# A change to a kernel

A Trainium2 kernel in Tile for eight cores. Each change is traced through the code before it is run; then its result is given, and at the end why.

## The inputs

From the reference program:

~~~python
kernel_name = 'mk_macaron_d1_jaxref_r8_4f4652'
~~~

The reference program's inputs, by name, type and shape, before any split over the cores:

~~~text
L0_attn_x: bfloat16 [4, 256, 256]
L0_attn_Wr: bfloat16 [256, 256]
L0_attn_Wk: bfloat16 [256, 256]
L0_attn_Wv: bfloat16 [256, 256]
L0_attn_Wg: bfloat16 [256, 256]
L0_attn_Wo: bfloat16 [256, 256]
L0_attn_time_decay: bfloat16 [16, 16]
L0_attn_time_first: bfloat16 [16, 16]
L0_attn_tm_k: bfloat16 [256]
L0_attn_tm_v: bfloat16 [256]
L0_attn_tm_r: bfloat16 [256]
L0_attn_tm_g: bfloat16 [256]
L0_attn_ln_w: bfloat16 [256]
L0_attn_ln_b: bfloat16 [256]
L0_ffn_gate_weight: bfloat16 [16, 256]
L0_ffn_e_score_correction_bias: bfloat16 [16]
L0_ffn_gate_proj: bfloat16 [16, 176, 256]
L0_ffn_up_proj: bfloat16 [16, 176, 256]
L0_ffn_down_proj: bfloat16 [16, 256, 176]
L0_ffn_shared_gate_w: bfloat16 [352, 256]
L0_ffn_shared_up_w: bfloat16 [352, 256]
L0_ffn_shared_down_w: bfloat16 [256, 352]
~~~

## The kernel

This version passes the check below. Parts that the changes do not touch are left out, as marked.

~~~python
import ml_dtypes
import numpy as np
import concourse.bass as bass
import concourse.tile as tile
from concourse import mybir
from concourse.libnrt import PhysicalAddress, get_dma_mask_from_physical, logical_to_physical_core_id
BF = mybir.dt.bfloat16
HF = mybir.dt.float16
F32 = mybir.dt.float32
I32 = mybir.dt.int32
ALU = mybir.AluOpType
ACT = mybir.ActivationFunctionType
AX = mybir.AxisListType
POOL = mybir.EngineType.Pool
GROUPS = [list(range(8))]
NI = 1584
NCH = 13
def input_shard_spec():
    pair = ("core_a", "core_b")
    return {
        "L0_attn_x": (pair, None, None),
        "L0_attn_Wr": ("hbm", None),
# ... lines 23 to 35 left out
def _route(arm, rank):
    lg = arm.logical
    src = logical_to_physical_core_id(lg, arm.node_id_4, trn_type="TRN2")
    dst = logical_to_physical_core_id(lg - lg % 8 + rank, arm.node_id_4, trn_type="TRN2")
    pa = PhysicalAddress.from_phys(dst)
    return dict(pid=pa.pnc, routing_id=pa.rid, dma_engine_mask=get_dma_mask_from_physical(src, dst))
def _const_f32():
# ... lines 43 to 54 left out
    return c
def _const_b16():
    p = np.arange(128)
    c = np.zeros((128, 4, 128), np.float32)
    c[:, 0] = np.eye(128)
    c[:, 1] = p[:, None] // 16 == p[None, :] // 16
    c[:, 2] = (p[None, :] // 16) % 2 == 0
    c[:, 3] = (p[None, :] // 16) % 2 == 1
    return c.astype(ml_dtypes.bfloat16)
def _const_esel():
    c = np.zeros((16, 2, 128), np.float32)
    for half in range(2):
        for k in range(8):
            c[8 * half + k, half, 16 * k:16 * k + 16] = 1.0
    return c.reshape(16, 256).astype(ml_dtypes.bfloat16)
def kernel(tc, ins, outs):
    nc = tc.nc
    d_cf = nc.inline_tensor(_const_f32(), name="c_f32")
    d_cb = nc.inline_tensor(_const_b16(), name="c_b16")
    d_es = nc.inline_tensor(_const_esel(), name="c_es")
    out = outs[0]
    with (
        tc.tile_pool(name="sb", bufs=1) as sb,
        tc.tile_pool(name="wk", bufs=3) as wk,
        tc.tile_pool(name="ps", bufs=2, space=bass.MemoryType.PSUM) as ps,
        tc.manual_schedule(engines={mybir.EngineType.PE}),
    ):
        def psA(): return ps.tile([128, 512], F32, name="pA", tag="A")
        def psB(): return ps.tile([128, 512], F32, name="pB", tag="B")
        def psT(dt=BF): return ps.tile([128, 1024], dt, name="pT", tag="T")
        def psTf(): return ps.tile([128, 512], F32, name="pTf", tag="T")
        def psY(): return ps.tile([128, 512], F32, name="pY", tag="Y")
        SYNC = mybir.DependencyInfo(mybir.DependencyClass.Sync, mybir.DependencyReason.DATA)
        NOSYNC = mybir.DependencyInfo(mybir.DependencyClass.NoSync, mybir.DependencyReason.DATA)
        def table(name, behind=None):
            t = nc.scalar.preload_act_table_set(name)
            if behind is not None:
                tc.add_manual_dep(t.ins, behind.ins.name, NOSYNC, reason="table order")
            return t
        LOGEXP, SILU = "natural_log_exp_and_others", "silu_and_others"
        table(LOGEXP)
        eps = sb.tile([128, 1], F32, name="eps")
        nc.vector.memset(eps[:], 1e-5)
        x = sb.tile([128, 2, 256], BF, name="x")
        cf = sb.tile([128, 64], F32, name="cf")
        cb16 = sb.tile([128, 4, 128], BF, name="cb16")
        td = sb.tile([128, 2], BF, name="td")
        tdb = sb.tile([128, 128], BF, name="tdb")
        gw = sb.tile([16, 256], BF, name="gw")
        biasb = sb.tile([128, 16], BF, name="biasb")
        gn = sb.tile([128, NCH, 256], BF, name="gn")
        un = sb.tile([128, NCH, 256], BF, name="un")
        dn = sb.tile([128, 2, NI], BF, name="dn")
        nc.sync.dma_start(out=x[:], in_=ins["L0_attn_x"][0].rearrange("(t p) h -> p t h", p=128))
        nc.sync.dma_start(out=cb16[:], in_=d_cb[:])
        nc.scalar.dma_start(out=td[:, 0:1], in_=ins["L0_attn_time_decay"].rearrange("h (d o) -> (h d) o", o=1))
        nc.scalar.dma_start(out=tdb[:], in_=ins["L0_attn_time_decay"].rearrange("h d -> (h d)").partition_broadcast(128))
# ... lines 112 to 122 left out
        nc.sync.dma_start(out=dn[:, :, 1408:1584], in_=ins["L0_ffn_shared_down_w"].rearrange("(r p) i -> p r i", p=128))
        for r in range(2):
            nc.sync.dma_start(out=dn[:, r, 0:1408].rearrange("p (e i) -> p e i", i=176),
                              in_=ins["L0_ffn_down_proj"][:, r * 128:(r + 1) * 128, :].rearrange("e p i -> p e i"))
        es = sb.tile([16, 128], BF, name="es")
        pid = nc.sync.partition_id()
        nc.sync.dma_start(out=es[:], in_=d_es[:, bass.ds(nc.sync.snap((pid % 2) * 128), 128)])
        wn = sb.tile([128, 4, 256], BF, name="wn")
        for n, key in enumerate(("Wr", "Wk", "Wv", "Wg")):
            nc.sync.dma_start(out=wn[:, n, :], in_=ins["L0_attn_" + key][:, :])
        won = sb.tile([128, 2, 128], BF, name="won")
        nc.sync.dma_start(out=won[:], in_=ins["L0_attn_Wo"].rearrange("(r p) c -> p r c", p=128))
        tm = sb.tile([128, 4, 2], BF, name="tm")
# ... lines 136 to 138 left out
        lnw = sb.tile([128, 2, 256], BF, name="lnw")
        nc.sync.dma_start(out=lnw[:, 0, :], in_=ins["L0_attn_ln_w"][:].partition_broadcast(128))
        nc.sync.dma_start(out=lnw[:, 1, :], in_=ins["L0_attn_ln_b"][:].partition_broadcast(128))
        identb = cb16[:, 0, :]
        bob = cb16[:, 1, :]
        warm_w = sb.tile([128, 128], HF, name="warm_w")
        warm_x = sb.tile([128, 512], HF, name="warm_x")
        nc.vector.memset(warm_w[:], 0.0)
        nc.vector.memset(warm_x[:], 0.0)
        fin = sb.tile([128, 2, 8, 256], HF, name="fin")
        recv1 = sb.tile([128, 2, 256], HF, name="recv1")
        recv2 = sb.tile([128, 2, 256], HF, name="recv2")
        nc.gpsimd.memset(fin[:], 0.0)
        def warm(n, after):
            P = psTf()
            for k in range(n):
                m = nc.tensor.matmul(P[:, 0:512], warm_w[:], warm_x[:], start=True, stop=True)
                if k == 0 and after is not None:
                    tc.add_manual_dep(m.ins, after.ins.name, SYNC, reason="filler")
        warm(5, None)
        def evac(on_dve, dst, src):
            if on_dve:
                nc.vector.tensor_copy(dst, src)
            else:
                nc.scalar.copy(dst, src)
        def ln_tile(src):
            st = wk.tile([128, 6], F32, name="st", bufs=4)
            nc.vector.bn_stats(st[:], src)
            mv = wk.tile([128, 2], F32, name="mv", bufs=4)
            nc.vector.bn_aggr(mv[:], st[:])
            return mv
        def ln_rs(mv, behind=None):
            lg = wk.tile([128, 1], F32, name="lg", bufs=4)
            first = nc.scalar.activation(lg[:], mv[:, 1:2], ACT.Ln, bias=eps[:])
            if behind is not None:
                tc.add_manual_dep(first.ins, behind.ins.name, NOSYNC, reason="table order")
            rs = wk.tile([128, 1], F32, name="rs", bufs=4)
            return rs, nc.scalar.activation(rs[:], lg[:], ACT.Exp, scale=-0.5)
        identh = sb.tile([128, 128], HF, name="identh")
        gT = sb.tile([128, 2, NI], BF, name="gT")
        uT = sb.tile([128, 2, NI], BF, name="uT")
        dT = sb.tile([128, NCH, 256], BF, name="dT")
        def norm_T(src, t, mv, rs, dst, off=0):
            xn = wk.tile([128, 256], HF, name="xn")
            nc.vector.tensor_scalar(xn[:], src, mv[:, 0:1], rs[:], ALU.subtract, ALU.mult)
            pt = psT(HF)
            for c in range(2):
                nc.tensor.transpose(pt[:, c * 128:(c + 1) * 128], xn[:, c * 128:(c + 1) * 128], identh[:])
            nc.vector.tensor_copy(dst[:, :, off + t * 128:off + (t + 1) * 128], pt[:, 0:256].rearrange("p (c k) -> p c k", c=2))
        def routing(pl, scales, tag):
            th = wk.tile([128, 2, 16], F32, name="th")
            if scales is None:
                nc.scalar.activation(th[:].rearrange("p t e -> p (t e)"), pl[:, 0:32], ACT.Tanh, scale=0.5)
            else:
                for t in range(2):
                    nc.scalar.activation(th[:, t, :], pl[:, t * 16:(t + 1) * 16], ACT.Tanh, scale=scales[:, t:t + 1])
            sf = wk.tile([128, 2, 16], F32, name="sf")
            nc.vector.scalar_tensor_tensor(sf[:], th[:], 0.5, biasp[:].unsqueeze(1).broadcast_to([128, 2, 16]),
                                           ALU.mult, ALU.add)
            v = sf[:].rearrange("p t (g a b) -> p (t g) a b", g=4, a=2)
            hi = wk.tile([128, 8, 2], F32, name="hi")
            pr = wk.tile([128, 8, 2], F32, name="pr")
            nc.vector.tensor_tensor(hi[:], v[:, :, :, 0], v[:, :, :, 1], ALU.max)
            nc.vector.tensor_tensor(pr[:], v[:, :, :, 0], v[:, :, :, 1], ALU.add)
            hs = wk.tile([128, 8], F32, name="hs")
            pm = wk.tile([128, 8], F32, name="pm")
            nc.vector.tensor_tensor(hs[:], hi[:, :, 0], hi[:, :, 1], ALU.add)
            nc.vector.tensor_tensor(pm[:], pr[:, :, 0], pr[:, :, 1], ALU.max)
            sc = wk.tile([128, 2, 16], F32, name="sc")
            nc.vector.tensor_scalar(sc[:], th[:], 0.5, 0.5, ALU.mult, ALU.add)
            gs = wk.tile([128, 2, 4], F32, name="gs")
            nc.vector.tensor_tensor(gs[:].rearrange("p t g -> p (t g)"), hs[:], pm[:], ALU.max)
            df = wk.tile([128, 2, 4, 4], F32, name="df")
            nc.vector.tensor_tensor(df[:], gs[:].unsqueeze(2).broadcast_to([128, 2, 4, 4]),
                                    gs[:].unsqueeze(3).broadcast_to([128, 2, 4, 4]), ALU.subtract)
            gt = wk.tile([128, 2, 4, 4], F32, name="gt")
            nc.vector.tensor_tensor(gt[:], df[:], cf[:, 16:48].rearrange("p (t g j) -> p t g j", t=2, g=4), ALU.is_gt)
            rk = wk.tile([128, 2, 4], F32, name="rk")
            nc.vector.tensor_reduce(rk[:], gt[:], AX.X, ALU.add)
            tmp = wk.tile([128, 2, 16], F32, name="tmp")
            nc.vector.scalar_tensor_tensor(tmp[:].rearrange("p t (g k) -> p (t g) k", g=4),
                                           rk[:].rearrange("p t g -> p (t g)").unsqueeze(2).broadcast_to([128, 8, 4]), 1.5,
                                           sf[:].rearrange("p t (g k) -> p (t g) k", g=4), ALU.is_lt, ALU.mult)
            rep = wk.tile([128, 2, 16], F32, name="rep")
            m8 = wk.tile([128, 2, 8], F32, name="m8")
            den = wk.tile([128, 2], F32, name="den")
            ws = wk.tile([128, 2, 16], F32, name="ws")
            for t in range(2):
                nc.vector.max(m8[:, t, :], tmp[:, t, :])
            nc.vector.memset(m8[:, :, 6:8], -3.0e38)
            for t in range(2):
                nc.vector.match_replace(rep[:, t, :], m8[:, t, :], tmp[:, t, :], -1.0e30)
            nc.vector.scalar_tensor_tensor(ws[:], rep[:], -5.0e29, sc[:], ALU.is_lt, ALU.mult)
            nc.vector.tensor_reduce(den[:], ws[:], AX.X, ALU.add)
            de = wk.tile([128, 2], F32, name="de")
            nc.vector.tensor_scalar(de[:], den[:], 1e-20, 0.8, ALU.add, ALU.mult)
            rec = wk.tile([128, 2], F32, name="rec")
            nc.vector.reciprocal(rec[:], de[:])
            cb = sb.tile([128, 2, 16], HF, name="cb" + tag)
            nc.vector.tensor_tensor(cb[:], ws[:], rec[:].unsqueeze(2).broadcast_to([128, 2, 16]), ALU.mult)
            return cb
        def expand_T(cb, tag):
            P = psT(HF)
            for t in range(2):
                nc.tensor.transpose(P[0:16, t * 128:(t + 1) * 128], cb[:, t, :], identh[:])
            cbT = sb.tile([16, 256], HF, name="cbT" + tag)
            nc.vector.tensor_copy(cbT[:], P[0:16, 0:256])
            return cbT
        def expand(cbT, tag):
            P = psTf()
            nc.tensor.matmul(P[:, 0:256], es[:], cbT[:], start=True, stop=True)
            C = sb.tile([128, 256], HF, name="C" + tag)
            nc.scalar.copy(C[:], P[:, 0:256])
            return C
        t1 = sb.tile([128, NCH, 256], HF, name="t1")
        t2 = sb.tile([128, 11, 256], HF, name="t2")
        def rows(c):
            return 48 if c == NCH - 1 else 128
        def gate_up(xT, p, help_dve=False, behind=None, mid=None):
            G, U = psA(), psB()
            cs = list(range(2 * p, min(2 * p + 2, NCH)))
            for dst, wt in ((G, gT), (U, uT)):
                if wt is uT and mid is not None:
                    mid()
                for j, c in enumerate(cs):
                    r = rows(c)
                    for h in range(2):
                        nc.tensor.matmul(dst[0:r, j * 256:(j + 1) * 256], wt[:, h, c * 128:c * 128 + r], xT[:, h, :],
                                         start=h == 0, stop=h == 1)
            r, w = rows(cs[0]), 256 * len(cs)
            dst = t1[0:r, cs[0]:cs[-1] + 1].rearrange("p j k -> p (j k)")
            if help_dve:
                sg = wk.tile([128, 512], HF, name="sgh")
                uu = wk.tile([128, 512], HF, name="uuh")
                nc.scalar.activation(sg[0:r, 0:w], G[0:r, 0:w], ACT.Silu)
                nc.scalar.copy(uu[0:r, 0:w], U[0:r, 0:w])
                nc.vector.tensor_tensor(dst, uu[0:r, 0:w], sg[0:r, 0:w], ALU.mult)
            else:
                sg = wk.tile([128, 512], F32, name="sg")
                m = nc.scalar.activation(sg[0:r, 0:w], G[0:r, 0:w], ACT.Silu)
                if behind is not None:
                    tc.add_manual_dep(m.ins, behind.ins.name, NOSYNC, reason="table order")
                nc.vector.tensor_tensor(dst, U[0:r, 0:w], sg[0:r, 0:w], ALU.mult)
        def down(Y, t, cols=slice(0, 256)):
            k = slice(t * 128, (t + 1) * 128)
            for c in [12] + list(range(12)):
                r = rows(c)
                src = t2 if c < 11 else t1
                m = nc.tensor.matmul(Y[:, cols], src[0:r, c, k], dT[0:r, c, cols], start=c == 12, stop=c == 11)
            return m
        def weigh(C, t, pool=(), chunks=((0, 4), (4, 8), (8, 11))):
            k = slice(t * 128, (t + 1) * 128)
            for c0, c1 in chunks:
                eng = nc.gpsimd if c0 in pool else nc.vector
                eng.tensor_tensor(t2[:, c0:c1, k], t1[:, c0:c1, k], C[:, k].unsqueeze(1).broadcast_to([128, c1 - c0, 128]), ALU.mult)
        def weights_gu(k, n):
            nat, dst = ((gn, gT), (un, uT))[n]
            c0, c1 = 4 * k, min(4 * k + 4, NCH)
            P = psT()
            for h in range(2):
                for c in range(c0, c1):
                    r = rows(c)
                    nc.tensor.transpose(P[:, h * 512 + (c - c0) * 128:h * 512 + (c - c0) * 128 + r],
                                        nat[0:r, c, h * 128:(h + 1) * 128], identb[0:r, 0:r])
            w = min(c1 * 128, NI) - c0 * 128
            evac(n, dst[:, :, c0 * 128:c0 * 128 + w], P[:].rearrange("p (h n) -> p h n", h=2)[:, :, 0:w])
        def weights_d(c0, c1):
            P = psT()
            for c in range(c0, c1):
                for h in range(2):
                    col = (c - c0) * 256 + h * 128
                    src = dn[:, h, c:1408:11] if c < 11 else dn[:, h, 1408 + (c - 11) * 128:1408 + (c - 11) * 128 + rows(c)]
                    nc.tensor.transpose(P[0:rows(c), col:col + 128], src, identb)
            if c0 < 11:
                evac(c0 == 4, dT[:, c0:c1, :], P[:, 0:(c1 - c0) * 256].rearrange("p (c k) -> p c k", k=256))
            else:
                nc.scalar.mul(dT[:, 11, :], P[:, 0:256], 0.5)
                nc.scalar.mul(dT[0:48, 12, :], P[0:48, 256:512], 0.5)
        xTr = sb.tile([128, 2, 256], BF, name="xTr")
        xT = sb.tile([128, 2, 256], HF, name="xTa")
        mvs = [ln_tile(x[:, t, :]) for t in range(2)]
        rst = [ln_rs(mv) for mv in mvs]
        nc.vector.tensor_copy(identh[:], identb)
        weights_gu(0, 0)
        for t in range(2):
            norm_T(x[:, t, :], t, mvs[t], rst[t][0], xT)
        lam = sb.tile([128, 1], F32, name="lam")
        lamb = sb.tile([128, 128], F32, name="lamb")
        wpow = sb.tile([128, 9], F32, name="wpow")
        wtab = sb.tile([128, 128], F32, name="wtab")
        nc.scalar.activation(lam[:], td[:, 0:1], ACT.Exp)
        nc.scalar.activation(lamb[:], tdb[:], ACT.Exp)
        nc.scalar.activation(wpow[:], cf[:, 0:9], ACT.Exp, scale=lam[:])
        lexp = nc.scalar.activation(wtab[:], lamb[:], ACT.Exp, scale=cf[:, 9:10])
        tsilu = table(SILU, lexp)
        for _, lnx in rst:
            tc.add_manual_dep(tsilu.ins, lnx.ins.name, NOSYNC, reason="table order")
        weights_gu(0, 1)
        pt = psT()
# ... lines 338 to 341 left out
        gsum = wk.tile([16, 1], F32, name="gsum")
        nc.vector.tensor_reduce(gsum[:], gw[:], AX.X, ALU.add)
        gm = wk.tile([16, 1], F32, name="gm")
        nc.vector.tensor_scalar(gm[:], gsum[:], 1.0 / 256.0, None, ALU.mult)
        gwc = sb.tile([16, 256], F32, name="gwc")
        nc.vector.tensor_scalar(gwc[:], gw[:], gm[:], None, ALU.subtract)
        ghl = sb.tile([16, 2, 256], BF, name="ghl")
        nc.vector.tensor_copy(ghl[:, 0, :], gwc[:])
        nc.vector.tensor_tensor(ghl[:, 1, :], gwc[:], ghl[:, 0, :], ALU.subtract)
        gwT = sb.tile([128, 3, 2, 16], BF, name="gwT")
        pt = psT()
        for n, src in enumerate((gw[:], ghl[:, 0, :], ghl[:, 1, :])):
# ... lines 354 to 356 left out
        biasp = sb.tile([128, 16], F32, name="biasp")
        nc.gpsimd.tensor_scalar(biasp[:], biasb[:], 0.5, None, ALU.add)
        rh = sb.tile([128, 2], F32, name="rh")
        for t in range(2):
            nc.vector.tensor_scalar(rh[:, t:t + 1], rst[t][0][:], 0.5, None, ALU.mult)
        weights_gu(1, 0)
        weights_gu(1, 1)
        gate_up(xT, 0, behind=tsilu)
# ... lines 365 to 370 left out
        cb = routing(pl, rh, "a")
        weights_gu(2, 0)
        weights_gu(2, 1)
        gate_up(xT, 1)
        weights_gu(3, 0)
        weights_gu(3, 1)
        gate_up(xT, 2)
        gate_up(xT, 3)
        gate_up(xT, 6)
        weights_d(11, 13)
        gate_up(xT, 4)
        weights_d(0, 4)
        gate_up(xT, 5)
        weights_d(4, 8)
        weights_d(8, 11)
        tm32 = sb.tile([128, 4, 2], F32, name="tm32")
        nc.gpsimd.tensor_copy(tm32[:], tm[:])
        wT = sb.tile([128, 4, 2, 128], BF, name="wT")
        wA = sb.tile([128, 4, 2, 128], HF, name="wA")
        wS = sb.tile([128, 4, 2, 128], HF, name="wS")
        woT = sb.tile([128, 256], BF, name="woT")
        P = psT()
# ... lines 393 to 398 left out
        P = psT()
# ... lines 400 to 402 left out
        cbT = expand_T(cb, "a")
        C = expand(cbT, "a")
        Y = [psY(), psY()]
        for t in range(2):
            weigh(C, t, pool=(8,))
        down(Y[0], 0)
        last_down = down(Y[1], 1)
        lw = sb.tile([128, 8, 128], HF, name="lw")
        uf = sb.tile([128, 1], F32, name="uf")
# ... lines 412 to 415 left out
        wt2 = sb.tile([128, 2, 128], F32, name="wt2")
        nc.gpsimd.tensor_tensor(wt2[:], wtab[:].unsqueeze(1).broadcast_to([128, 2, 128]), cb16[:, 2:4, :], ALU.mult)
        w8 = sb.tile([128, 16, 18], F32, name="w8")
        nc.gpsimd.memset(w8[:], 0.0)
        nc.gpsimd.tensor_scalar(w8[:, :, 1:17], w8[:, :, 1:17], wpow[:, 8:9], None, ALU.add)
        gsb = sb.tile([128, 2, 16, 18], F32, name="gsb")
        nc.gpsimd.memset(gsb[:], 0.0)
        wp16 = sb.tile([128, 8], HF, name="wp16")
        nc.gpsimd.tensor_copy(wp16[:], wpow[:, 0:8])
        Sx = sb.tile([128, 2, 16, 18], HF, name="Sx")
        snd1 = sb.tile([128, 2, 256], HF, name="snd1")
        snd2 = sb.tile([128, 2, 256], HF, name="snd2")
        snd3 = sb.tile([128, 2, 256], HF, name="snd3")
        x1s = sb.tile([128, 2, 256], F32, name="x1s")
        x2 = sb.tile([128, 2, 256], F32, name="x2")
        with tc.collective(replica_groups=GROUPS, shared_outs=[recv1[:], recv2[:], fin[:]], sems=5) as cc:
            nc.scalar.copy(snd1[:, 0, :], Y[0][:, 0:256])
            ls = nc.scalar.copy(snd1[:, 1, :], Y[1][:, 0:256])
            tl = table(LOGEXP, ls)
            warm(2, last_down)
            for arm in tc.SwitchCoreId([POOL], n=128):
                cc.remote_dma(recv1[:], snd1[:], remote_sem=cc.sems[0], **_route(arm, arm.logical % 8 ^ 1))
            low1 = sb.tile([128, 2, 256], HF, name="low1")
            X1 = [psA(), psB()]
            for t in range(2):
                nc.vector.tensor_tensor(low1[:, t, :], Y[t][:, 0:256], snd1[:, t, :], ALU.subtract)
# ... lines 442 to 444 left out
            cc.wait_inc(cc.sems[0], 16, acquire=[recv1[:]])
            for t in range(2):
                nc.tensor.matmul(X1[t][:, 0:256], identh[:], recv1[:, t, :], start=False, stop=True)
            aT = sb.tile([128, 2, 257], HF, name="aT")
# ... lines 449 to 451 left out
            rst = [ln_rs(mv, tl) for mv in mvs]
            tsilu = table(SILU, rst[1][1])
            tc.add_manual_dep(tsilu.ins, rst[0][1].ins.name, NOSYNC, reason="table order")
            warm(4, None)
            pts = []
            for t in range(2):
                an = wk.tile([128, 256], HF, name="xn")
                nc.vector.tensor_scalar(an[:], X1[t][:, 0:256], mvs[t][:, 0:1], rst[t][0][:], ALU.subtract, ALU.mult)
                pt = psT(HF)
                for c in range(2):
                    nc.tensor.transpose(pt[:, c * 128:(c + 1) * 128], an[:, c * 128:(c + 1) * 128], identh[:])
                pts.append(pt)
            for t in range(2):
                nc.vector.tensor_copy(aT[:, :, 1 + t * 128:129 + t * 128], pts[t][:, 0:256].rearrange("p (c k) -> p c k", c=2))
                if t == 0:
                    nc.vector.tensor_copy(aT[:, :, 0:1], pts[0][:, 0:256].rearrange("p (c k) -> p c k", c=2)[:, :, 1:2])
            for t in range(2):
                nc.scalar.copy(x1s[:, t, :], X1[t][:, 0:256])
            x1b = sb.tile([128, 2, 256], F32, name="x1b")
            srcs = ((0, wS), (1, wA))
            K, V = psA(), [psB(), psB()]
# ... lines 473 to 478 left out
            k2 = sb.tile([128, 2, 2, 128], HF, name="k2")
            vm = [sb.tile([128, 4, 128], HF, name=f"vm{t}") for t in range(2)]
# ... lines 481 to 486 left out
            def project(n):
                Pp = psY()
                for i, (o, wt) in enumerate(srcs):
                    for c in range(2):
                        nc.tensor.matmul(Pp[:, 0:256], wt[:, n, c, :], aT[:, c, o:o + 256], start=i == 0 and c == 0,
                                         stop=i == 1 and c == 1)
                return Pp
            rT = sb.tile([128, 288], HF, name="rT")
            kT = sb.tile([128, 256], HF, name="kT")
            vT = sb.tile([128, 256], HF, name="vT")
            gTt = sb.tile([128, 256], HF, name="gTt")
            nc.gpsimd.memset(rT[:, 256:288], 0.0)
            def by_position(dst, src):
                nc.scalar.copy(dst[:, 0:256].rearrange("p (o c) -> p o c", c=32), src[:, 0:256].rearrange("p (c o) -> p o c", o=8))
# ... lines 501 to 522 left out
            O = psY()
            Ov = O[:, 0:256].rearrange("p (o c) -> p o c", c=32)
            nc.tensor.matmul(O[:, 0:256], warm_w[:], warm_x[:, 0:256], start=True, stop=False)
            rp = sb.tile([128, 8, 32], HF, name="rp")
# ... lines 527 to 529 left out
            for i in range(4):
                w = 256 - 64 * i
                pd = sb.tile([128, 2, w], HF, name=f"pd{i}")
# ... lines 533 to 536 left out
            S2 = sb.tile([128, 2, 2, 16, 18], HF, name="S2")
            def scan(half):
                nc.vector.tensor_tensor_scan(Sx[:, half].rearrange("p j c -> p (j c)"), w8[:].rearrange("p j c -> p (j c)"),
                                             gsb[:, half].rearrange("p j c -> p (j c)"), 0.0, ALU.mult, ALU.add)
            def split_heads(half):
                for par in range(2):
                    nc.vector.tensor_scalar(S2[:, half, par].rearrange("p j c -> p (j c)"),
                                            Sx[:, half].rearrange("p j c -> p (j c)"), cf[:, 48 + par:49 + par], None, ALU.mult)
            def inter(half):
                S2f = S2[:, half].rearrange("p a j c -> p (a j) c")
                for c in range(16):
                    for q in range(4):
                        rows_ = slice(32 * q, 32 * q + 32)
                        nc.tensor.matmul(Ov[rows_, :, 16 * half + c], S2f[rows_, :, c], rp[rows_, :, 16 * half + c],
                                         start=False, stop=False, tile_position=(32 * q, 32 * q))
            def intra(i):
                w = 256 - 64 * i
                Pd = psB() if i % 2 else psA()
                for e in range(2):
                    nc.tensor.matmul(Pd[:, e * w:(e + 1) * w], lw[:, 2 * i + e, :], pds[i][:, e, :], start=True, stop=True)
                return Pd
            def times_v(i, Pd):
                w = 256 - 64 * i
                qd = sb.tile([128, 2, w], HF, name=f"qd{i}")
                src = Pd[:, 0:2 * w].rearrange("p (e k) -> p e k", e=2)
                if i:
                    be = sb.tile([128, 2, w], HF, name=f"be{i}")
                    nc.scalar.copy(be[:], src)
                    src = be[:]
                eng = nc.gpsimd if i > 1 else nc.vector
                eng.tensor_tensor(qd[:], src, vT[:, 0:w].unsqueeze(1).broadcast_to([128, 2, w]), ALU.mult)
                return qd
            def accumulate(i, qd):
                w = 256 - 64 * i
                nc.tensor.matmul(O[:, 64 * i:256], identh[:], qd[:, 0, :], start=False, stop=False)
                nc.tensor.matmul(O[:, 64 * i + 32:256], identh[:], qd[:, 1, 0:w - 32], start=False, stop=i == 3)
# ... lines 573 to 585 left out
            og = sb.tile([128, 256], HF, name="og")
# ... lines 587 to 594 left out
            tl = table(LOGEXP, ls)
            for arm in tc.SwitchCoreId([POOL], n=128):
                cc.remote_dma(recv2[:], snd2[:], remote_sem=cc.sems[1], **_route(arm, arm.logical % 8 ^ 1))
            low2 = sb.tile([128, 2, 256], HF, name="low2")
# ... lines 599 to 605 left out
            cc.wait_inc(cc.sems[1], 16, acquire=[recv2[:]])
            for t in range(2):
                nc.tensor.matmul(Yw[t][:, 0:256], identh[:], recv2[:, t, :], start=False, stop=True)
            st = [wk.tile([128, 6], F32, name="st", bufs=4) for t in range(4)]
            mvs = [wk.tile([128, 2], F32, name="mv", bufs=4) for t in range(4)]
            y2 = sb.tile([128, 2, 256], F32, name="y2")
            def scaled(t):
                nc.vector.scalar_tensor_tensor(y2[:, t, :], Yw[t][:, 0:256], mvs[t][:, 0:1], lnw[:, 0, :], ALU.subtract, ALU.mult)
            def residual(t):
                return nc.vector.scalar_tensor_tensor(x2[:, t, :], y2[:, t, :], rst[t][0][:], x1b[:, t, :], ALU.mult, ALU.add)
# ... lines 616 to 619 left out
            rst = [ln_rs(mvs[t], tl) for t in range(2)]
# ... lines 621 to 632 left out
            xT = sb.tile([128, 2, 256], HF, name="xTd")
            rst = [ln_rs(mv) for mv in mv2]
            tsilu = table(SILU, rst[1][1])
            tc.add_manual_dep(tsilu.ins, rst[0][1].ins.name, NOSYNC, reason="table order")
            pts = []
            for t in range(2):
                xn = wk.tile([128, 256], HF, name="xn")
                nc.vector.tensor_scalar(xn[:], x2[:, t, :], mv2[t][:, 0:1], rst[t][0][:], ALU.subtract, ALU.mult)
                pt = psT(HF)
                for c in range(2):
                    nc.tensor.transpose(pt[:, c * 128:(c + 1) * 128], xn[:, c * 128:(c + 1) * 128], identh[:])
                pts.append(pt)
            for t in range(2):
                nc.vector.tensor_copy(xT[:, :, t * 128:(t + 1) * 128], pts[t][:, 0:256].rearrange("p (c k) -> p c k", c=2))
# ... lines 647 to 654 left out
            def hook_T():
                box["cbT"] = expand_T(cb, "d")
# ... lines 657 to 659 left out
            C = expand(box["cbT"], "d")
# ... lines 661 to 671 left out
            for arm in tc.SwitchCoreId([POOL], n=128):
                me = arm.logical % 8
                for n, (t, cols) in enumerate(parts):
                    cc.remote_dma(fin[:, t, me, cols], snd3[:, t, cols], remote_sem=cc.sems[2 + n], **_route(arm, 0))
                if me == 0:
                    for n, (t, cols) in enumerate(parts):
                        cc.wait_inc(cc.sems[2 + n], 96, acquire=[fin[:, t, :, cols]])
            for n, (t, cols) in enumerate(parts):
                w = cols.stop - cols.start
                ob = sb.tile([128, 4, w], BF, name=f"ob{n}")
# ... lines 682 to 687 left out
~~~

## The check

Each version is built for the chip and then run in the instruction-level simulator with its race detector on. The run must end, and the outputs must be finite and agree with the reference within bounds. A version can fail by a data race, a semaphore race, a deadlock, NaN or inf, wrong values, a read of memory that it has not written, or a refusal by the build. The simulator fills memory that was never written with NaN and refuses most reads of bytes that still belong to an earlier tile. Tile gives a tile its slot at its first write; tiles of one tag take their slots in the order in which the code first writes them, while other ready work may be reordered; a deadlock over slots is found when the kernel is built. The race detector takes semaphore waits and drains, with what follows from them, as order. Queue order serves between TensorE's matmuls and transposes, except in the row-tile case below; on another engine it does not order a compute instruction's write after an earlier compute instruction's read, whatever the distance. It also counts as data races, when nothing orders them, two engines on one PSUM bank and 32-partition quadrant, reads included; two matmuls from different row tiles of one tiling mode into one bank and quadrant; and two Pool instructions in which different Q7 cores both read or both write the same 16 partitions, the cores being counted from each operand's start partition. A wait on an engine's compute instruction covers its earlier compute instructions. Most reads of SBUF or PSUM bytes last written under another tensor's name are refused, padding included.

## Change 1, to the kernel above

~~~diff
--- before.py
+++ after.py
@@ -52,6 +52,7 @@
     c[:, 16:48] = lm.reshape(1, 32)
     for par in range(2):
         c[:, 48 + par] = (tok // 16) % 2 == par
+    c[:, 50] = np.e
     return c
 def _const_b16():
     p = np.arange(128)
@@ -86,15 +87,7 @@
         def psY(): return ps.tile([128, 512], F32, name="pY", tag="Y")
         SYNC = mybir.DependencyInfo(mybir.DependencyClass.Sync, mybir.DependencyReason.DATA)
         NOSYNC = mybir.DependencyInfo(mybir.DependencyClass.NoSync, mybir.DependencyReason.DATA)
-        def table(name, behind=None):
-            t = nc.scalar.preload_act_table_set(name)
-            if behind is not None:
-                tc.add_manual_dep(t.ins, behind.ins.name, NOSYNC, reason="table order")
-            return t
-        LOGEXP, SILU = "natural_log_exp_and_others", "silu_and_others"
-        table(LOGEXP)
-        eps = sb.tile([128, 1], F32, name="eps")
-        nc.vector.memset(eps[:], 1e-5)
+        nc.scalar.preload_act_table_set("silu_and_others")
         x = sb.tile([128, 2, 256], BF, name="x")
         cf = sb.tile([128, 64], F32, name="cf")
         cb16 = sb.tile([128, 4, 128], BF, name="cb16")
@@ -104,11 +97,10 @@
         biasb = sb.tile([128, 16], BF, name="biasb")
         gn = sb.tile([128, NCH, 256], BF, name="gn")
         un = sb.tile([128, NCH, 256], BF, name="un")
-        dn = sb.tile([128, 2, NI], BF, name="dn")
+        dn = sb.tile([128, 8, 2, 176], BF, name="dn")
+        dsn = sb.tile([128, 2, 176], BF, name="dsn")
         nc.sync.dma_start(out=x[:], in_=ins["L0_attn_x"][0].rearrange("(t p) h -> p t h", p=128))
-        nc.sync.dma_start(out=cb16[:], in_=d_cb[:])
-        nc.scalar.dma_start(out=td[:, 0:1], in_=ins["L0_attn_time_decay"].rearrange("h (d o) -> (h d) o", o=1))
-        nc.scalar.dma_start(out=tdb[:], in_=ins["L0_attn_time_decay"].rearrange("h d -> (h d)").partition_broadcast(128))
+        nc.scalar.dma_start(out=cb16[:, 0, :], in_=d_cb[:, 0, :])
         nc.scalar.dma_start(out=gw[:], in_=ins["L0_ffn_gate_weight"][:, :])
         nc.scalar.dma_start(out=cf[:], in_=d_cf[:])
         nc.scalar.dma_start(out=biasb[:], in_=ins["L0_ffn_e_score_correction_bias"][:].partition_broadcast(128))
@@ -120,10 +112,12 @@
         for nat, key in ((gn, "L0_ffn_shared_gate_w"), (un, "L0_ffn_shared_up_w")):
             nc.sync.dma_start(out=nat[:, 11, :], in_=ins[key][0:128, :])
             nc.sync.dma_start(out=nat[0:48, 12, :], in_=ins[key][128:176, :])
-        nc.sync.dma_start(out=dn[:, :, 1408:1584], in_=ins["L0_ffn_shared_down_w"].rearrange("(r p) i -> p r i", p=128))
-        for r in range(2):
-            nc.sync.dma_start(out=dn[:, r, 0:1408].rearrange("p (e i) -> p e i", i=176),
-                              in_=ins["L0_ffn_down_proj"][:, r * 128:(r + 1) * 128, :].rearrange("e p i -> p e i"))
+        nc.sync.dma_start(out=dsn[:], in_=ins["L0_ffn_shared_down_w"].rearrange("(p r) i -> p r i", r=2))
+        for e in range(0, 8, 4):
+            nc.sync.dma_start(out=dn[:, e:e + 4], in_=ins["L0_ffn_down_proj"][e:e + 4].rearrange("e (p r) i -> p e r i", r=2))
+        nc.sync.dma_start(out=td[:, 0:1], in_=ins["L0_attn_time_decay"].rearrange("h (d o) -> (h d) o", o=1))
+        nc.sync.dma_start(out=tdb[:], in_=ins["L0_attn_time_decay"].rearrange("h d -> (h d)").partition_broadcast(128))
+        nc.sync.dma_start(out=cb16[:, 1:4, :], in_=d_cb[:, 1:4, :])
         es = sb.tile([16, 128], BF, name="es")
         pid = nc.sync.partition_id()
         nc.sync.dma_start(out=es[:], in_=d_es[:, bass.ds(nc.sync.snap((pid % 2) * 128), 128)])
@@ -141,6 +135,8 @@
         nc.sync.dma_start(out=lnw[:, 1, :], in_=ins["L0_attn_ln_b"][:].partition_broadcast(128))
         identb = cb16[:, 0, :]
         bob = cb16[:, 1, :]
+        mhalf = sb.tile([128, 1], F32, name="mhalf")
+        nc.vector.memset(mhalf[:], -0.5)
         warm_w = sb.tile([128, 128], HF, name="warm_w")
         warm_x = sb.tile([128, 512], HF, name="warm_x")
         nc.vector.memset(warm_w[:], 0.0)
@@ -148,7 +144,6 @@
         fin = sb.tile([128, 2, 8, 256], HF, name="fin")
         recv1 = sb.tile([128, 2, 256], HF, name="recv1")
         recv2 = sb.tile([128, 2, 256], HF, name="recv2")
-        nc.gpsimd.memset(fin[:], 0.0)
         def warm(n, after):
             P = psTf()
             for k in range(n):
@@ -167,24 +162,28 @@
             mv = wk.tile([128, 2], F32, name="mv", bufs=4)
             nc.vector.bn_aggr(mv[:], st[:])
             return mv
-        def ln_rs(mv, behind=None):
-            lg = wk.tile([128, 1], F32, name="lg", bufs=4)
-            first = nc.scalar.activation(lg[:], mv[:, 1:2], ACT.Ln, bias=eps[:])
-            if behind is not None:
-                tc.add_manual_dep(first.ins, behind.ins.name, NOSYNC, reason="table order")
+        def ln_rs(mv):
             rs = wk.tile([128, 1], F32, name="rs", bufs=4)
-            return rs, nc.scalar.activation(rs[:], lg[:], ACT.Exp, scale=-0.5)
+            ve = wk.tile([128, 1], F32, name="ve", bufs=4)
+            nc.gpsimd.tensor_scalar(ve[:], mv[:, 1:2], 1e-5, None, ALU.add)
+            nc.gpsimd.tensor_tensor(rs[:], ve[:], mhalf[:], ALU.pow)
+            return rs
         identh = sb.tile([128, 128], HF, name="identh")
         gT = sb.tile([128, 2, NI], BF, name="gT")
         uT = sb.tile([128, 2, NI], BF, name="uT")
         dT = sb.tile([128, NCH, 256], BF, name="dT")
-        def norm_T(src, t, mv, rs, dst, off=0):
-            xn = wk.tile([128, 256], HF, name="xn")
-            nc.vector.tensor_scalar(xn[:], src, mv[:, 0:1], rs[:], ALU.subtract, ALU.mult)
-            pt = psT(HF)
-            for c in range(2):
-                nc.tensor.transpose(pt[:, c * 128:(c + 1) * 128], xn[:, c * 128:(c + 1) * 128], identh[:])
-            nc.vector.tensor_copy(dst[:, :, off + t * 128:off + (t + 1) * 128], pt[:, 0:256].rearrange("p (c k) -> p c k", c=2))
+        def norm_T(src, mvs, rst, dst, off=0):
+            pts = []
+            for t in range(2):
+                xn = wk.tile([128, 256], HF, name="xn")
+                nc.vector.tensor_scalar(xn[:], src(t), mvs[t][:, 0:1], rst[t][:], ALU.subtract, ALU.mult)
+                pt = psT(HF)
+                for c in range(2):
+                    nc.tensor.transpose(pt[:, c * 128:(c + 1) * 128], xn[:, c * 128:(c + 1) * 128], identh[:])
+                pts.append(pt)
+            for t in range(2):
+                nc.vector.tensor_copy(dst[:, :, off + t * 128:off + (t + 1) * 128], pts[t][:, 0:256].rearrange("p (c k) -> p c k", c=2))
+            return pts
         def routing(pl, scales, tag):
             th = wk.tile([128, 2, 16], F32, name="th")
             if scales is None:
@@ -254,7 +253,7 @@
         t2 = sb.tile([128, 11, 256], HF, name="t2")
         def rows(c):
             return 48 if c == NCH - 1 else 128
-        def gate_up(xT, p, help_dve=False, behind=None, mid=None):
+        def gate_up(xT, p, help_dve=False, mid=None):
             G, U = psA(), psB()
             cs = list(range(2 * p, min(2 * p + 2, NCH)))
             for dst, wt in ((G, gT), (U, uT)):
@@ -275,9 +274,7 @@
                 nc.vector.tensor_tensor(dst, uu[0:r, 0:w], sg[0:r, 0:w], ALU.mult)
             else:
                 sg = wk.tile([128, 512], F32, name="sg")
-                m = nc.scalar.activation(sg[0:r, 0:w], G[0:r, 0:w], ACT.Silu)
-                if behind is not None:
-                    tc.add_manual_dep(m.ins, behind.ins.name, NOSYNC, reason="table order")
+                nc.scalar.activation(sg[0:r, 0:w], G[0:r, 0:w], ACT.Silu)
                 nc.vector.tensor_tensor(dst, U[0:r, 0:w], sg[0:r, 0:w], ALU.mult)
         def down(Y, t, cols=slice(0, 256)):
             k = slice(t * 128, (t + 1) * 128)
@@ -305,63 +302,55 @@
         def weights_d(c0, c1):
             P = psT()
             for c in range(c0, c1):
-                for h in range(2):
-                    col = (c - c0) * 256 + h * 128
-                    src = dn[:, h, c:1408:11] if c < 11 else dn[:, h, 1408 + (c - 11) * 128:1408 + (c - 11) * 128 + rows(c)]
-                    nc.tensor.transpose(P[0:rows(c), col:col + 128], src, identb)
+                for r in range(2):
+                    col = (c - c0) * 256 + r
+                    n = rows(c)
+                    src = dn[:, :, r, c::11] if c < 11 else dsn[:, r, (c - 11) * 128:(c - 11) * 128 + n]
+                    nc.tensor.transpose(P[0:n, col:col + 256:2], src, identb)
             if c0 < 11:
                 evac(c0 == 4, dT[:, c0:c1, :], P[:, 0:(c1 - c0) * 256].rearrange("p (c k) -> p c k", k=256))
             else:
                 nc.scalar.mul(dT[:, 11, :], P[:, 0:256], 0.5)
                 nc.scalar.mul(dT[0:48, 12, :], P[0:48, 256:512], 0.5)
+        def weigh_pair(C, p):
+            c0, c1 = 2 * p, min(2 * p + 2, 11)
+            nc.vector.tensor_tensor(t2[:, c0:c1, :], t1[:, c0:c1, :], C[:].unsqueeze(1).broadcast_to([128, c1 - c0, 256]), ALU.mult)
+        ffn1_order = tc.manual_schedule(engines={mybir.EngineType.DVE, mybir.EngineType.Activation})
+        ffn1_order.__enter__()
         xTr = sb.tile([128, 2, 256], BF, name="xTr")
         xT = sb.tile([128, 2, 256], HF, name="xTa")
+        gsum = wk.tile([16, 1], F32, name="gsum")
+        gm = wk.tile([16, 1], F32, name="gm")
+        gwc = sb.tile([16, 256], F32, name="gwc")
+        ghl = sb.tile([16, 2, 256], BF, name="ghl")
+        nc.scalar.activation(gwc[:], gw[:], ACT.Copy, accum_out=gsum[:])
+        nc.scalar.mul(gm[:], gsum[:], -1.0 / 256.0)
+        nc.scalar.activation(gwc[:], gw[:], ACT.Identity, bias=gm[:])
+        nc.scalar.copy(ghl[:, 0, :], gwc[:])
         mvs = [ln_tile(x[:, t, :]) for t in range(2)]
         rst = [ln_rs(mv) for mv in mvs]
         nc.vector.tensor_copy(identh[:], identb)
-        weights_gu(0, 0)
-        for t in range(2):
-            norm_T(x[:, t, :], t, mvs[t], rst[t][0], xT)
-        lam = sb.tile([128, 1], F32, name="lam")
-        lamb = sb.tile([128, 128], F32, name="lamb")
-        wpow = sb.tile([128, 9], F32, name="wpow")
-        wtab = sb.tile([128, 128], F32, name="wtab")
-        nc.scalar.activation(lam[:], td[:, 0:1], ACT.Exp)
-        nc.scalar.activation(lamb[:], tdb[:], ACT.Exp)
-        nc.scalar.activation(wpow[:], cf[:, 0:9], ACT.Exp, scale=lam[:])
-        lexp = nc.scalar.activation(wtab[:], lamb[:], ACT.Exp, scale=cf[:, 9:10])
-        tsilu = table(SILU, lexp)
-        for _, lnx in rst:
-            tc.add_manual_dep(tsilu.ins, lnx.ins.name, NOSYNC, reason="table order")
-        weights_gu(0, 1)
         pt = psT()
         for c in range(2):
             for t in range(2):
                 nc.tensor.transpose(pt[:, c * 256 + t * 128:c * 256 + t * 128 + 128], x[:, t, c * 128:(c + 1) * 128], identb)
         nc.scalar.copy(xTr[:].rearrange("p c k -> p (c k)"), pt[:, 0:512])
-        gsum = wk.tile([16, 1], F32, name="gsum")
-        nc.vector.tensor_reduce(gsum[:], gw[:], AX.X, ALU.add)
-        gm = wk.tile([16, 1], F32, name="gm")
-        nc.vector.tensor_scalar(gm[:], gsum[:], 1.0 / 256.0, None, ALU.mult)
-        gwc = sb.tile([16, 256], F32, name="gwc")
-        nc.vector.tensor_scalar(gwc[:], gw[:], gm[:], None, ALU.subtract)
-        ghl = sb.tile([16, 2, 256], BF, name="ghl")
-        nc.vector.tensor_copy(ghl[:, 0, :], gwc[:])
-        nc.vector.tensor_tensor(ghl[:, 1, :], gwc[:], ghl[:, 0, :], ALU.subtract)
+        nc.gpsimd.tensor_tensor(ghl[:, 1, :], gwc[:], ghl[:, 0, :], ALU.subtract)
+        rh = sb.tile([128, 2], F32, name="rh")
+        for t in range(2):
+            nc.gpsimd.tensor_scalar(rh[:, t:t + 1], rst[t][:], 0.5, None, ALU.mult)
+        biasp = sb.tile([128, 16], F32, name="biasp")
+        nc.gpsimd.tensor_scalar(biasp[:], biasb[:], 0.5, None, ALU.add)
+        norm_T(lambda t: x[:, t, :], mvs, rst, xT)
+        weights_gu(0, 0)
+        weights_gu(0, 1)
         gwT = sb.tile([128, 3, 2, 16], BF, name="gwT")
         pt = psT()
         for n, src in enumerate((gw[:], ghl[:, 0, :], ghl[:, 1, :])):
             for c in range(2):
                 nc.tensor.transpose(pt[:, (2 * n + c) * 16:(2 * n + c + 1) * 16], src[:, c * 128:(c + 1) * 128], identb[0:16, 0:16])
         nc.vector.tensor_copy(gwT[:].rearrange("p n c e -> p (n c e)"), pt[:, 0:96])
-        biasp = sb.tile([128, 16], F32, name="biasp")
-        nc.gpsimd.tensor_scalar(biasp[:], biasb[:], 0.5, None, ALU.add)
-        rh = sb.tile([128, 2], F32, name="rh")
-        for t in range(2):
-            nc.vector.tensor_scalar(rh[:, t:t + 1], rst[t][0][:], 0.5, None, ALU.mult)
         weights_gu(1, 0)
-        weights_gu(1, 1)
-        gate_up(xT, 0, behind=tsilu)
         pl = psY()
         for t in range(2):
             for c in range(2):
@@ -369,19 +358,29 @@
                     nc.tensor.matmul(pl[:, t * 16:(t + 1) * 16], xTr[:, c, t * 128:(t + 1) * 128], gwT[:, 1 + n, c, :],
                                      start=c == 0 and n == 0, stop=c == 1 and n == 1)
         cb = routing(pl, rh, "a")
+        weights_gu(1, 1)
+        gate_up(xT, 0)
+        gate_up(xT, 1)
+        cbT = expand_T(cb, "a")
         weights_gu(2, 0)
         weights_gu(2, 1)
-        gate_up(xT, 1)
+        C = expand(cbT, "a")
+        gate_up(xT, 2)
+        weigh_pair(C, 0)
+        weigh_pair(C, 1)
+        gate_up(xT, 3)
         weights_gu(3, 0)
         weights_gu(3, 1)
-        gate_up(xT, 2)
-        gate_up(xT, 3)
-        gate_up(xT, 6)
+        weigh_pair(C, 2)
         weights_d(11, 13)
         gate_up(xT, 4)
+        weigh_pair(C, 3)
         weights_d(0, 4)
+        gate_up(xT, 6)
+        weigh_pair(C, 4)
+        weights_d(4, 8)
         gate_up(xT, 5)
-        weights_d(4, 8)
+        weigh_pair(C, 5)
         weights_d(8, 11)
         tm32 = sb.tile([128, 4, 2], F32, name="tm32")
         nc.gpsimd.tensor_copy(tm32[:], tm[:])
@@ -400,13 +399,25 @@
         for c in range(2):
             nc.tensor.transpose(P[:, c * 128:(c + 1) * 128], won[:, c, :], identb)
         nc.scalar.mul(woT[:], P[:, 0:256], 0.5)
-        cbT = expand_T(cb, "a")
-        C = expand(cbT, "a")
+        snd1 = sb.tile([128, 2, 256], HF, name="snd1")
+        low1 = sb.tile([128, 2, 256], HF, name="low1")
         Y = [psY(), psY()]
         for t in range(2):
-            weigh(C, t, pool=(8,))
-        down(Y[0], 0)
-        last_down = down(Y[1], 1)
+            last_down = down(Y[t], t)
+            ls = nc.scalar.copy(snd1[:, t, :], Y[t][:, 0:256])
+            nc.vector.tensor_tensor(low1[:, t, :], Y[t][:, 0:256], snd1[:, t, :], ALU.subtract)
+        ffn1_order.__exit__(None, None, None)
+        lam = sb.tile([128, 1], F32, name="lam")
+        lamb = sb.tile([128, 128], F32, name="lamb")
+        wpow = sb.tile([128, 9], F32, name="wpow")
+        wtab = sb.tile([128, 128], F32, name="wtab")
+        ecol = cf[:, 50:51]
+        nc.gpsimd.tensor_tensor(lam[:], ecol, td[:, 0:1], ALU.pow)
+        nc.gpsimd.tensor_tensor(lamb[:], ecol.broadcast_to([128, 128]), tdb[:], ALU.pow)
+        nc.gpsimd.tensor_scalar(wpow[:], cf[:, 0:9], lam[:], None, ALU.mult)
+        nc.gpsimd.tensor_tensor(wpow[:], ecol.broadcast_to([128, 9]), wpow[:], ALU.pow)
+        nc.gpsimd.tensor_scalar(wtab[:], lamb[:], cf[:, 9:10], None, ALU.mult)
+        nc.gpsimd.tensor_tensor(wtab[:], ecol.broadcast_to([128, 128]), wtab[:], ALU.pow)
         lw = sb.tile([128, 8, 128], HF, name="lw")
         uf = sb.tile([128, 1], F32, name="uf")
         nc.gpsimd.tensor_copy(uf[:], td[:, 1:2])
@@ -423,48 +434,32 @@
         wp16 = sb.tile([128, 8], HF, name="wp16")
         nc.gpsimd.tensor_copy(wp16[:], wpow[:, 0:8])
         Sx = sb.tile([128, 2, 16, 18], HF, name="Sx")
-        snd1 = sb.tile([128, 2, 256], HF, name="snd1")
+        nc.gpsimd.memset(fin[:], 0.0)
         snd2 = sb.tile([128, 2, 256], HF, name="snd2")
         snd3 = sb.tile([128, 2, 256], HF, name="snd3")
         x1s = sb.tile([128, 2, 256], F32, name="x1s")
         x2 = sb.tile([128, 2, 256], F32, name="x2")
-        with tc.collective(replica_groups=GROUPS, shared_outs=[recv1[:], recv2[:], fin[:]], sems=5) as cc:
-            nc.scalar.copy(snd1[:, 0, :], Y[0][:, 0:256])
-            ls = nc.scalar.copy(snd1[:, 1, :], Y[1][:, 0:256])
-            tl = table(LOGEXP, ls)
+        with tc.collective(replica_groups=GROUPS, shared_outs=[recv1[:], recv2[:], fin[:]], sems=7) as cc:
             warm(2, last_down)
             for arm in tc.SwitchCoreId([POOL], n=128):
-                cc.remote_dma(recv1[:], snd1[:], remote_sem=cc.sems[0], **_route(arm, arm.logical % 8 ^ 1))
-            low1 = sb.tile([128, 2, 256], HF, name="low1")
+                for t in range(2):
+                    cc.remote_dma(recv1[:, t, :], snd1[:, t, :], remote_sem=cc.sems[t], **_route(arm, arm.logical % 8 ^ 1))
             X1 = [psA(), psB()]
             for t in range(2):
-                nc.vector.tensor_tensor(low1[:, t, :], Y[t][:, 0:256], snd1[:, t, :], ALU.subtract)
                 nc.tensor.matmul(X1[t][:, 0:256], identb, x[:, t, :], start=True, stop=False)
                 nc.tensor.matmul(X1[t][:, 0:256], identh[:], snd1[:, t, :], start=False, stop=False)
                 nc.tensor.matmul(X1[t][:, 0:256], identh[:], low1[:, t, :], start=False, stop=False)
-            cc.wait_inc(cc.sems[0], 16, acquire=[recv1[:]])
-            for t in range(2):
+            for t in range(2):
+                cc.wait_inc(cc.sems[t], 16, acquire=[recv1[:, t, :]])
                 nc.tensor.matmul(X1[t][:, 0:256], identh[:], recv1[:, t, :], start=False, stop=True)
             aT = sb.tile([128, 2, 257], HF, name="aT")
             dve_order = tc.manual_schedule(engines={mybir.EngineType.DVE})
             dve_order.__enter__()
             mvs = [ln_tile(X1[t][:, 0:256]) for t in range(2)]
-            rst = [ln_rs(mv, tl) for mv in mvs]
-            tsilu = table(SILU, rst[1][1])
-            tc.add_manual_dep(tsilu.ins, rst[0][1].ins.name, NOSYNC, reason="table order")
+            rst = [ln_rs(mv) for mv in mvs]
             warm(4, None)
-            pts = []
-            for t in range(2):
-                an = wk.tile([128, 256], HF, name="xn")
-                nc.vector.tensor_scalar(an[:], X1[t][:, 0:256], mvs[t][:, 0:1], rst[t][0][:], ALU.subtract, ALU.mult)
-                pt = psT(HF)
-                for c in range(2):
-                    nc.tensor.transpose(pt[:, c * 128:(c + 1) * 128], an[:, c * 128:(c + 1) * 128], identh[:])
-                pts.append(pt)
-            for t in range(2):
-                nc.vector.tensor_copy(aT[:, :, 1 + t * 128:129 + t * 128], pts[t][:, 0:256].rearrange("p (c k) -> p c k", c=2))
-                if t == 0:
-                    nc.vector.tensor_copy(aT[:, :, 0:1], pts[0][:, 0:256].rearrange("p (c k) -> p c k", c=2)[:, :, 1:2])
+            pts = norm_T(lambda t: X1[t][:, 0:256], mvs, rst, aT, 1)
+            nc.vector.tensor_copy(aT[:, :, 0:1], pts[0][:, 0:256].rearrange("p (c k) -> p c k", c=2)[:, :, 1:2])
             for t in range(2):
                 nc.scalar.copy(x1s[:, t, :], X1[t][:, 0:256])
             x1b = sb.tile([128, 2, 256], F32, name="x1b")
@@ -592,9 +587,9 @@
                 nc.tensor.matmul(Pw[t][:, 0:256], og[:, k], woT[:], start=True, stop=True)
             nc.scalar.copy(snd2[:, 0, :], Pw[0][:, 0:256])
             ls = nc.scalar.copy(snd2[:, 1, :], Pw[1][:, 0:256])
-            tl = table(LOGEXP, ls)
             for arm in tc.SwitchCoreId([POOL], n=128):
-                cc.remote_dma(recv2[:], snd2[:], remote_sem=cc.sems[1], **_route(arm, arm.logical % 8 ^ 1))
+                for t in range(2):
+                    cc.remote_dma(recv2[:, t, :], snd2[:, t, :], remote_sem=cc.sems[2 + t], **_route(arm, arm.logical % 8 ^ 1))
             low2 = sb.tile([128, 2, 256], HF, name="low2")
             Yw = [psB(), psB()]
             for t in range(2):
@@ -603,8 +598,8 @@
                 nc.tensor.matmul(Yw[t][:, 0:256], identh[:], low2[:, t, :], start=False, stop=False)
             nc.gpsimd.tensor_tensor(x1b[:], x1s[:], lnw[:, 1:2, :].broadcast_to([128, 2, 256]), ALU.add)
             warm(2, ls)
-            cc.wait_inc(cc.sems[1], 16, acquire=[recv2[:]])
-            for t in range(2):
+            for t in range(2):
+                cc.wait_inc(cc.sems[2 + t], 16, acquire=[recv2[:, t, :]])
                 nc.tensor.matmul(Yw[t][:, 0:256], identh[:], recv2[:, t, :], start=False, stop=True)
             st = [wk.tile([128, 6], F32, name="st", bufs=4) for t in range(4)]
             mvs = [wk.tile([128, 2], F32, name="mv", bufs=4) for t in range(4)]
@@ -612,12 +607,12 @@
             def scaled(t):
                 nc.vector.scalar_tensor_tensor(y2[:, t, :], Yw[t][:, 0:256], mvs[t][:, 0:1], lnw[:, 0, :], ALU.subtract, ALU.mult)
             def residual(t):
-                return nc.vector.scalar_tensor_tensor(x2[:, t, :], y2[:, t, :], rst[t][0][:], x1b[:, t, :], ALU.mult, ALU.add)
+                return nc.vector.scalar_tensor_tensor(x2[:, t, :], y2[:, t, :], rst[t][:], x1b[:, t, :], ALU.mult, ALU.add)
             for t in range(2):
                 nc.vector.bn_stats(st[t][:], Yw[t][:, 0:256])
             for t in range(2):
                 nc.vector.bn_aggr(mvs[t][:], st[t][:])
-            rst = [ln_rs(mvs[t], tl) for t in range(2)]
+            rst = [ln_rs(mvs[t]) for t in range(2)]
             warm(4, None)
             scaled(0)
             l2 = residual(0)
@@ -632,18 +627,7 @@
             warm(4, lag)
             xT = sb.tile([128, 2, 256], HF, name="xTd")
             rst = [ln_rs(mv) for mv in mv2]
-            tsilu = table(SILU, rst[1][1])
-            tc.add_manual_dep(tsilu.ins, rst[0][1].ins.name, NOSYNC, reason="table order")
-            pts = []
-            for t in range(2):
-                xn = wk.tile([128, 256], HF, name="xn")
-                nc.vector.tensor_scalar(xn[:], x2[:, t, :], mv2[t][:, 0:1], rst[t][0][:], ALU.subtract, ALU.mult)
-                pt = psT(HF)
-                for c in range(2):
-                    nc.tensor.transpose(pt[:, c * 128:(c + 1) * 128], xn[:, c * 128:(c + 1) * 128], identh[:])
-                pts.append(pt)
-            for t in range(2):
-                nc.vector.tensor_copy(xT[:, :, t * 128:(t + 1) * 128], pts[t][:, 0:256].rearrange("p (c k) -> p c k", c=2))
+            norm_T(lambda t: x2[:, t, :], mv2, rst, xT)
             dve_order.__exit__(None, None, None)
             pl = psY()
             for t in range(2):
@@ -672,10 +656,10 @@
             for arm in tc.SwitchCoreId([POOL], n=128):
                 me = arm.logical % 8
                 for n, (t, cols) in enumerate(parts):
-                    cc.remote_dma(fin[:, t, me, cols], snd3[:, t, cols], remote_sem=cc.sems[2 + n], **_route(arm, 0))
+                    cc.remote_dma(fin[:, t, me, cols], snd3[:, t, cols], remote_sem=cc.sems[4 + n], **_route(arm, 0))
                 if me == 0:
                     for n, (t, cols) in enumerate(parts):
-                        cc.wait_inc(cc.sems[2 + n], 96, acquire=[fin[:, t, :, cols]])
+                        cc.wait_inc(cc.sems[4 + n], 96, acquire=[fin[:, t, :, cols]])
             for n, (t, cols) in enumerate(parts):
                 w = cols.stop - cols.start
                 ob = sb.tile([128, 4, w], BF, name=f"ob{n}")
~~~

### Trace

1. The diff, in order:
- `_const_f32`: column 50 becomes `np.e`.
- Table helper and `eps` go; one silu table preload stays.
- `dn` becomes [128, 8, 2, 176] and `dsn` [128, 2, 176] is new; their DMAs use rows `(p r)`; small DMAs change order or queue.
- `mhalf` is added; the `fin` memset moves to just before the collective.
- `ln_rs` becomes Pool add and pow; `norm_T` handles both tiles, two tag T slots.
- `gate_up` drops `behind`.
- `weights_d` writes PSUM at column step 2; `weigh_pair` is new.
- FFN1 is reordered under a DVE and Activation manual schedule.
- `lam`, `lamb`, `wpow`, `wtab` move to Pool pow.
- `snd1`, `low1` move before the collective; sends split per t; sems go from 5 to 7.

2. Constants and Pool pow. Does `ecol` read something unwritten? `cf` is 64 wide and loaded whole by `nc.scalar.dma_start(out=cf[:], in_=d_cf[:])`, so column 50 arrives. Most of `_const_f32` is left out, but the new store is the last before `return c`. pow(e, td) is exp(td), pow(e, cf·lam) is the old `wpow`, and `wtab` follows likewise. `mhalf` is memset to -0.5, giving (var+1e-5)^-0.5. All operands are SBUF, as Pool needs; the Trainium skill's rule that GpSimd cannot reach PSUM is met, since `mv` is in SBUF. Chains such as `ve` to `rs` stay on the same partitions, and Tile inserts their waits. The Trainium skill does not say whether Pool takes pow.

3. Router weights. `gsum` is the sum of 256 columns, `gm` is -sum/256, and Identity with bias `gm` gives gw minus mean. `gwc` is written twice on Activation; the second write is the one `ghl` reads. The value matches the old subtraction.

4. DMA of `dn`. For e=0 and e=4 the destination `dn[:, e:e+4]` is [128, 4, 2, 176], and the source view is p, e, r, i. So row 2p+r of expert e lies at `dn[p, e, r, :]`. Bytes per partition: 8·2·176·2 = 5632 plus 704 for `dsn`, equal to the old 6336. `cb16` comes in two DMAs, column 0 and columns 1 to 3, covering all four.

5. FFN1 order and slots. Could tag T (two slots) lock? PE order is warm, xTr tile, two norm tiles, weights tiles. The xTr copy is ahead on Activation; both norm copies precede the DVE evacuation of `weights_gu(0, 1)`. Each later tag T tile has its reader earlier in every fixed queue than the reader of the tile replacing it. `expand_T` follows routing on DVE, and `expand` follows the `cbT` copy. No cycle shows in the printed lines. Tag Y: `pl` is read by routing, then two Y tiles; `down(Y[0])` needs only t1 and t2. Lines 393 to 402 are partly left out.

6. `weigh_pair` coverage. p=0 takes chunks 0,1; p=2 takes 4,5 after `gate_up(xT, 2)`; p=3 takes 6,7; p=4 takes 8,9 after `gate_up(xT, 4)`; p=5 has c0=10, c1=min(12,11)=11, after `gate_up(xT, 5)`. Chunks 11 and 12 remain in t1, and `down` takes t1 for them. `gate_up(xT, 6)` (chunk 12) follows `weights_gu(3, 0)` and `(3, 1)`. All eleven t2 chunks are filled.

7. `low1`: for each t, Activation copies Y[t] into `snd1`, then DVE reads Y[t] and that `snd1`. The data dependence keeps the two bank reads apart.

8. Collective. Semaphores 0,1 serve recv1, 2,3 serve recv2, and `4 + n` serves the last send. Five minus the old two left three parts, so indices 4 to 6 fit in 7. One sender targets each recv half and the wait is 16. The constant 96 for `fin` is unchanged; only its index moved, and the increment rule that makes it is not printed. The `fin` memset still precedes the `with`.

9. Removed table order. Ln and Exp leave the printed code, so the printed Silu, Tanh, Copy and Identity calls need no Ln/Exp switch. Any use of `eps`, `tl` or `tsilu` in left-out lines cannot be seen.

10. `weights_d`. `nc.tensor.transpose(P[0:n, col:col + 256:2], src, identb)` with `psT()` of BF. For c=c0, r=0: columns 0, 2, 4, ... 254; r=1: 1, 3, ... 255. By the written pattern the pair interleaves correctly to 2p+r, and `dn[:, :, r, c::11]` gives 8·16 = 128 rows in the old order e·16+k. For c-c0=3, r=1, col is 769 and the stop 1025, one beyond 1024; the last addressed element is 1023.

11. Does PSUM accept step 2 with two-byte elements from a transpose? The Trainium skill's PSUM page states that a PE transpose of 1- or 2-byte elements writes two slots as one 4-byte word, at the first slot's address, the second taking the other half whatever its own address. First pair, r=0: element 0 to column 0, element 1 to column 1 rather than 2. Second pair starts at column 4: elements 2 and 3 land in 4 and 5. Middle pair 32: columns 128, 129. Last pair 63: columns 252, 253. Columns 2, 3, 6, 7 and so on get nothing.

12. Then r=1 starts at column 1: element 0 goes to column 1, element 1 to column 0, replacing the r=0 word. The next pair at column 5 replaces 4 and 5. So all r=0 data are lost, r=1 data sit swapped, and half the columns keep old bytes. `evac` and the two `nc.scalar.mul` calls copy all 256 columns into `dT`. The old code wrote unit-step runs of 128, an even count, where every pair was an aligned word. No later line rewrites `dT`.

13. `down` multiplies t2 and t1 by this `dT` in both FFNs, so output columns become permuted and partly stale. If stale bytes are tracked as the words actually written, the evacuation would be refused instead; if tracked by the access pattern, the values are simply wrong. That rule is met on every schedule.

14. Weighing: slots, semaphores, chunk coverage and pow arithmetic close. The stepped two-byte transpose remains, and wrong values are the forecast. What keeps the doubt open is whether the simulator applies the word-pair rule; written by the bare access pattern, the result would be right.

Verdict before the run: it gives wrong values (chance of passing: 42 in 100).

### Result

The version was refused by the build.

~~~text
AssertionError: matmul: the stationary operand (lhsT) lowers to [[2816, 128], [352, 8], [11, 16]], which must be a [K, M] pattern with exactly one free dimension (got 3 dims including the partition dim); slice or rearrange lhsT so its free dims merge (the compiler back end: "RHS AP can only have one free dimension")
~~~

## Trying a fix

The message says that a transpose's stationary operand has two free dims, [352, 8] and [11, 16]. These belong to `dn[:, :, r, c::11]` in `weights_d`. The tile is [128, 8, 2, 176], so one expert spans 2·176 = 352 elements, while the 16 strided elements of one expert span 16·11 = 176. The dims would merge only if the expert step were 176, as in the old `dn[:, h, c:1408:11]`. The change's `(e, r, i)` layout set this off. The repair can supply, per r, one run of 1408 elements. A Pool copy into such a tile keeps the new DMAs as they are. Step 11 found a second fault on the same transpose: its two-byte output steps by 2. Unit-step halves, interleaved by the evacuation, mend all three evacuations. The slice stop 1025 also goes.

~~~diff
--- before.py
+++ after.py
@@ -304,13 +304,16 @@
             for c in range(c0, c1):
                 for r in range(2):
-                    col = (c - c0) * 256 + r
+                    col = (c - c0) * 256 + r * 128
                     n = rows(c)
-                    src = dn[:, :, r, c::11] if c < 11 else dsn[:, r, (c - 11) * 128:(c - 11) * 128 + n]
-                    nc.tensor.transpose(P[0:n, col:col + 256:2], src, identb)
+                    src = dr[:, r, c:1408:11] if c < 11 else dsn[:, r, (c - 11) * 128:(c - 11) * 128 + n]
+                    nc.tensor.transpose(P[0:n, col:col + 128], src, identb)
             if c0 < 11:
-                evac(c0 == 4, dT[:, c0:c1, :], P[:, 0:(c1 - c0) * 256].rearrange("p (c k) -> p c k", k=256))
+                evac(c0 == 4, dT[:, c0:c1, :].rearrange("p c (q r) -> p c q r", r=2),
+                     P[:, 0:(c1 - c0) * 256].rearrange("p (c r q) -> p c q r", r=2, q=128))
             else:
-                nc.scalar.mul(dT[:, 11, :], P[:, 0:256], 0.5)
-                nc.scalar.mul(dT[0:48, 12, :], P[0:48, 256:512], 0.5)
+                nc.scalar.mul(dT[:, 11, :].rearrange("p (q r) -> p q r", r=2),
+                              P[:, 0:256].rearrange("p (r q) -> p q r", r=2), 0.5)
+                nc.scalar.mul(dT[0:48, 12, :].rearrange("p (q r) -> p q r", r=2),
+                              P[0:48, 256:512].rearrange("p (r q) -> p q r", r=2), 0.5)
         def weigh_pair(C, p):
             c0, c1 = 2 * p, min(2 * p + 2, 11)
@@ -342,4 +345,7 @@
         biasp = sb.tile([128, 16], F32, name="biasp")
         nc.gpsimd.tensor_scalar(biasp[:], biasb[:], 0.5, None, ALU.add)
+        dr = sb.tile([128, 2, 1408], BF, name="dr")
+        for r in range(2):
+            nc.gpsimd.tensor_copy(dr[:, r, :].rearrange("p (e i) -> p e i", i=176), dn[:, :, r, :])
         norm_T(lambda t: x[:, t, :], mvs, rst, xT)
         weights_gu(0, 0)
~~~

Each routed operand is now 128 elements at step 11 in one free dim, in the order e·16+k. The unit-step transposes fill aligned words, and the evacuations put half r, column q at 2q+r. The Pool copies wait only for the `dn` DMAs, so they add no cycle of waits. New costs are 5632 bytes per partition and evacuations with three free dims. Pool's pow and the reordered slots are the main doubt. Chance of passing: 66 in 100.

The patched version passed the check.

The run confirms that the build accepts the operand and that the values agree; the patched version was not run on a chip. The patch cures the fault and keeps the new DMAs. It gives up the direct read of `dn`, adding 5632 bytes per partition and two Pool copies. "wait only for the `dn` DMAs" is false: they also share Pool's queue. The unit-step hunks were not tested alone.

## Why change 1 failed

The message supplies the deciding rule: a stationary operand must be a [K, M] pattern with exactly one free dimension. Before the change, `dn` was [128, 2, NI] with the eight experts packed 176 apart for each `h`. So `dn[:, h, c:1408:11]` was one run of 128 elements at step 11, and no `r` row lay between two experts.

On a chip. The build refuses this version, so no program exists and nothing reaches a chip.

The trace in hindsight. Step 10 stopped short. It wrote, truly as far as it goes, that "`dn[:, :, r, c::11]` gives 8·16 = 128 rows in the old order e·16+k", counting elements and their order but never forming the access pattern. Whether that pattern is legal as a stationary operand was never asked.

Step 4 is true: its byte count holds, and it named the `r` axis in `dn[p, e, r, :]`. It did not go on to the stride that this axis puts between the experts.

Step 5 said that `down(Y[0])` "needs only t1 and t2". That is false, since `down` also reads `dT`, as step 13 says; the refusal does not turn on it.

Steps 11 and 12 followed a different fault: the bf16 transpose into `P[0:n, col:col + 256:2]`. The Trainium skill's PSUM page supports that word-pair reading. The patched version does not have the stepped output, since `P[0:n, col:col + 128]` is unit step and the evacuations interleave the halves. The effect of the stepped output was not run, because the build stopped first.

Steps 13 and 14 and the verdict forecast wrong values, and step 14 held that by the bare access pattern "the result would be right". These forecasts are false: the version is refused whether or not the simulator applies the word-pair rule.

To carry over. When a change re-lays out a tile that a transpose or matmul reads as its stationary operand, write out the strides of the sliced operand and check that its free dims merge into one step and count.
